# A change to a kernel

A Trainium2 kernel in Tile for eight cores. Each change is traced through the code before it is run; then its result is given, and at the end why.

## The reference

~~~python
import numpy as np
import jax
import jax.numpy as jnp
def _softmax(x, axis=-1):
    return jax.nn.softmax(x, axis=axis)
def _gelu(x):
    return jax.nn.gelu(x, approximate=True)
def _silu(x):
    return jax.nn.silu(x)
def _sigmoid(x):
    return jax.nn.sigmoid(x)
def _layernorm(x, axis=-1, eps=1e-05):
    m = jnp.mean(x, axis=axis, keepdims=True)
    v = jnp.var(x, axis=axis, keepdims=True)
    return (x - m) / jnp.sqrt(v + eps)
def _scatter_add(tgt, idx, src, axis=0):
    return tgt.at[idx].add(src)
def _segment_sum(src, seg, n):
    return jax.ops.segment_sum(src, seg, n)
kernel_name = 'mk_adj_preln_d2_adj_r2_8fb99b'
def setup_float32(seed: int=0):
    np.random.seed(seed)
    _w = jnp.asarray
    def _rec_inputs():
        import jax
        import jax.numpy as jnp
        _gk = jax.random.key(0)
        x = -0.0005963 + 1.001 * jax.random.normal(jax.random.fold_in(_gk, 1), (2048, 256), jnp.float32)
        _a = jax.random.bernoulli(jax.random.fold_in(_gk, 2), 0.0078125, (2048, 2048))
        _af = _a.astype(jnp.float32)
        adj = _af
        return (x, adj)
    x, adj = _rec_inputs()
    def _L0_gnn_setup():
        import jax, jax.numpy as jnp
        import numpy as np
        N = 3072
        D_IN = 256
        D_OUT = 256
        DENSITY = 0.005
        key = jax.random.key(0)
        ks = jax.random.split(key, 12)
        x = jax.random.normal(ks[0], (N, D_IN), dtype=jnp.float32)
        adj_a = (jax.random.uniform(ks[1], (N, N)) < DENSITY).astype(jnp.float32)
        adj_b = (jax.random.uniform(ks[2], (N, N)) < DENSITY).astype(jnp.float32)
        W_sa = jax.random.normal(ks[3], (D_IN, D_OUT), dtype=jnp.float32) * (1.414 / np.sqrt(D_IN + D_OUT))
        a_sa = jax.random.normal(ks[4], (1, 2 * D_OUT), dtype=jnp.float32) * (1.414 / np.sqrt(1 + 2 * D_OUT))
        stdv = 1.0 / np.sqrt(D_OUT)
        W_gcnb = jax.random.uniform(ks[5], (D_IN, D_OUT), minval=-stdv, maxval=stdv, dtype=jnp.float32)
        b_gcnb = jax.random.uniform(ks[6], (D_OUT,), minval=-stdv, maxval=stdv, dtype=jnp.float32)
        s = 1.0 / np.sqrt(2 * D_IN)
        Wa = jax.random.uniform(ks[7], (1, 2 * D_IN), minval=-s, maxval=s, dtype=jnp.float32)
        ba = jax.random.uniform(ks[8], (1,), minval=-s, maxval=s, dtype=jnp.float32)
        Wb = jax.random.uniform(ks[9], (1, 2 * D_IN), minval=-s, maxval=s, dtype=jnp.float32)
        bb = jax.random.uniform(ks[10], (1,), minval=-s, maxval=s, dtype=jnp.float32)
        return {'x': x, 'adj_a': adj_a, 'adj_b': adj_b, 'W_sa': W_sa, 'a_sa': a_sa, 'W_gcnb': W_gcnb, 'b_gcnb': b_gcnb, 'Wa': Wa, 'ba': ba, 'Wb': Wb, 'bb': bb}
    _L0_gnn_all = _L0_gnn_setup()
    _L0_gnn_in = {k: v for k, v in _L0_gnn_all.items() if k in ('W_sa', 'a_sa', 'W_gcnb', 'b_gcnb', 'Wa', 'ba', 'Wb', 'bb')}
    del _L0_gnn_all
    def _L1_gnn_setup():
        import jax, jax.numpy as jnp
        import numpy as np
        N = 4096
        D_IN = 256
        D_OUT = 256
        NEG_BIG = -9000000000000000.0
        key = jax.random.key(0)
        kx, ka, kw, kb, kn, ke = jax.random.split(key, 6)
        x = jax.random.normal(kx, (N, D_IN), dtype=jnp.float32)
        adj = (jax.random.uniform(ka, (N, N)) > 0.9).astype(jnp.float32)
        stdv = 1.0 / np.sqrt(D_OUT)
        weight = jax.random.uniform(kw, (D_IN, D_OUT), minval=-stdv, maxval=stdv, dtype=jnp.float32)
        bias = jax.random.uniform(kb, (D_OUT,), minval=-stdv, maxval=stdv, dtype=jnp.float32)
        node_w = jax.random.uniform(kn, (D_IN, 1), minval=-1.0, maxval=1.0, dtype=jnp.float32)
        stdv_e = 1.0 / np.sqrt(D_IN)
        edge_w = jax.random.uniform(ke, (D_IN, D_IN), minval=-stdv_e, maxval=stdv_e, dtype=jnp.float32)
        return {'x': x, 'adj': adj, 'weight': weight, 'bias': bias, 'node_w': node_w, 'edge_w': edge_w}
    _L1_gnn_all = _L1_gnn_setup()
    _L1_gnn_in = {k: v for k, v in _L1_gnn_all.items() if k in ('weight', 'bias', 'node_w', 'edge_w')}
    del _L1_gnn_all
    return {'x': x, 'adj': adj, 'L0_gnn_W_sa': _L0_gnn_in['W_sa'], 'L0_gnn_a_sa': _L0_gnn_in['a_sa'], 'L0_gnn_W_gcnb': _L0_gnn_in['W_gcnb'], 'L0_gnn_b_gcnb': _L0_gnn_in['b_gcnb'], 'L0_gnn_Wa': _L0_gnn_in['Wa'], 'L0_gnn_ba': _L0_gnn_in['ba'], 'L0_gnn_Wb': _L0_gnn_in['Wb'], 'L0_gnn_bb': _L0_gnn_in['bb'], 'L1_gnn_weight': _L1_gnn_in['weight'], 'L1_gnn_bias': _L1_gnn_in['bias'], 'L1_gnn_node_w': _L1_gnn_in['node_w'], 'L1_gnn_edge_w': _L1_gnn_in['edge_w']}
def reference_float32(x, adj, L0_gnn_W_sa, L0_gnn_a_sa, L0_gnn_W_gcnb, L0_gnn_b_gcnb, L0_gnn_Wa, L0_gnn_ba, L0_gnn_Wb, L0_gnn_bb, L1_gnn_weight, L1_gnn_bias, L1_gnn_node_w, L1_gnn_edge_w):
    import jax
    import jax.numpy as jnp
    def _L0_gnn_ref(x, adj_a, adj_b, W_sa, a_sa, W_gcnb, b_gcnb, Wa, ba, Wb, bb):
        import jax, jax.numpy as jnp
        import numpy as np
        N = 3072
        D_IN = 256
        D_OUT = 256
        DENSITY = 0.005
        type_sum_a = adj_a @ x
        type_sum_b = adj_b @ x
        attn_a = jax.nn.sigmoid(jnp.concatenate([type_sum_a, x], axis=1) @ Wa.T + ba)
        attn_b = jax.nn.sigmoid(jnp.concatenate([type_sum_b, x], axis=1) @ Wb.T + bb)
        h = x @ W_sa
        Hd = h.shape[1]
        s_left = h @ a_sa[0, :Hd]
        s_right = h @ a_sa[0, Hd:]
        scores = s_left[:, None] + s_right[None, :]
        e = jnp.where(adj_a != 0, jnp.exp(-jax.nn.leaky_relu(scores, 0.01)), 0.0)
        attn = e / (jnp.sum(e, axis=1, keepdims=True) + 1e-05)
        x_a = attn @ h
        x_b = adj_b @ (x @ W_gcnb) + b_gcnb
        return jax.nn.sigmoid(attn_a * x_a + attn_b * x_b)
    def _L1_gnn_ref(x, adj, weight, bias, node_w, edge_w):
        import jax, jax.numpy as jnp
        import numpy as np
        N = 4096
        D_IN = 256
        D_OUT = 256
        NEG_BIG = -9000000000000000.0
        node_att = jax.nn.softmax(x @ node_w, axis=0)
        h = x @ edge_w
        e = h @ h.T
        e = jnp.where(adj > 0, e, NEG_BIG)
        edge_att = jax.nn.softmax(e, axis=1)
        combined_att = node_att * edge_att
        support = x @ weight
        output = adj * combined_att @ support
        return output + bias
    h = jnp.maximum(_layernorm(x, axis=-1), 0.0)
    x = x + _L0_gnn_ref(h, adj, adj, L0_gnn_W_sa, L0_gnn_a_sa, L0_gnn_W_gcnb, L0_gnn_b_gcnb, L0_gnn_Wa, L0_gnn_ba, L0_gnn_Wb, L0_gnn_bb)
    h = jnp.maximum(_layernorm(x, axis=-1), 0.0)
    x = x + _L1_gnn_ref(h, adj, L1_gnn_weight, L1_gnn_bias, L1_gnn_node_w, L1_gnn_edge_w)
    return x
_drawn_inputs = setup_float32
def setup_float32(seed=0):
    import zlib
    import numpy as np
    out = dict(_drawn_inputs(seed))
    spreads = {}
    factors = {'L0_gnn_W_sa': 3.599,
     'L0_gnn_a_sa': 61.982,
     'L0_gnn_b_gcnb': 26.481,
     'L0_gnn_Wa': 4.31,
     'L1_gnn_weight': 8.0,
     'L1_gnn_node_w': 8.0,
     'L1_gnn_edge_w': 8.0}
    for name, (base, spread) in spreads.items():
        noise = np.random.default_rng([zlib.crc32(name.encode()), seed]).standard_normal(out[name].shape)
        drawn = base * np.exp(spread * noise) if base else spread * noise
        out[name] = jnp.asarray(drawn.astype(out[name].dtype))
    for name, factor in factors.items():
        out[name] = (out[name] * factor).astype(out[name].dtype)
    return out
def setup_inputs():
    return {k: jnp.asarray(v).astype(jnp.bfloat16) for k, v in setup_float32(0).items()}
def reference(**inputs):
    out = reference_float32(**{k: v.astype(jnp.float32) for k, v in inputs.items()})
    return jax.tree.map(lambda v: v.astype(jnp.bfloat16), out)
~~~

## The kernel

This version passes the check below.

~~~python
from concourse import mybir
from concourse.masks import make_identity
A = mybir.AluOpType
F = mybir.ActivationFunctionType
E = mybir.EngineType
f32 = mybir.dt.float32
bf = mybir.dt.bfloat16
X = mybir.AxisListType.X
NEG = -9000000000000000.0
def input_shard_spec():
    eight = ("core_a", "core_b", "hbm")
    return {"x": (eight, None), "adj": (eight, None)}
def kernel(tc, ins, outs):
    with tc.manual_schedule(engines={E.PE, E.DVE, E.Activation, E.Pool, E.SP}):
        emit(tc, ins, outs)
def emit(tc, ins, outs):
    nc = tc.nc
    out = outs[0]
    V, S, G, T = nc.vector, nc.scalar, nc.gpsimd, nc.tensor
    sp, ac = nc.sync, nc.scalar
    with tc.sbuf_pool(name="sb", bufs=1) as sb, tc.sbuf_pool(name="wk", bufs=2) as wk, tc.psum_pool(
        name="ps", bufs=1
    ) as ps:
        def bank(b, shape, dt, name):
            return ps.tile(list(shape), dt, name=name, offset=2048 * b)
        def late(dma, after):
            tc.add_manual_dep(
                dma.ins,
                after.ins.name,
                mybir.DependencyInfo(mybir.DependencyClass.Sync, mybir.DependencyReason.DATA),
                reason="keep the DMA engines free for the exchange",
            )
        sra = sb.tile([128, 8, 2], f32, name="sra")
        h0a = [sb.tile([128, 8, 256], bf, name=f"h0a{t}") for t in range(2)]
        hwa = [sb.tile([128, 8, 258], bf, name=f"hwa{t}") for t in range(2)]
        kTa = [sb.tile([128, 8, 256], bf, name=f"kTa{t}") for t in range(2)]
        supa = [sb.tile([128, 8, 129], f32, name=f"supa{t}") for t in range(2)]
        oa = [sb.tile([128, 8, 256], bf, name=f"oa{t}") for t in range(2)]
        xb = sb.tile([128, 2, 256], bf, name="xb")
        sp.dma_start(out=xb[:], in_=ins["x"][:, :].rearrange("(t p) d -> p t d", p=128))
        Wsa = sb.tile([128, 2, 256], bf, name="Wsa")
        sp.dma_start(out=Wsa[:], in_=ins["L0_gnn_W_sa"][:, :].rearrange("(k p) h -> p k h", p=128))
        rowA = sb.tile([4, 128], bf, name="rowA")
        sp.dma_start(out=rowA[:], in_=ins["L0_gnn_a_sa"][:, :].rearrange("o (r c) -> (o r) c", c=128))
        adj = sb.tile([128, 2, 2048], bf, name="adj")
        adjv = ins["adj"][:, :].rearrange("(t p) j -> p t j", p=128)
        for h in range(2):
            sp.dma_start(out=adj[:, :, h * 1024 : h * 1024 + 1024], in_=adjv[:, :, h * 1024 : h * 1024 + 1024])
        rowB = sb.tile([10, 128], bf, name="rowB")
        sp.dma_start(out=rowB[0:4, :], in_=ins["L0_gnn_Wa"][:, :].rearrange("o (r c) -> (o r) c", c=128))
        sp.dma_start(out=rowB[4:8, :], in_=ins["L0_gnn_Wb"][:, :].rearrange("o (r c) -> (o r) c", c=128))
        sp.dma_start(out=rowB[8:10, :], in_=ins["L1_gnn_node_w"][:, :].rearrange("(r c) o -> (r o) c", c=128))
        brow = sb.tile([128, 258], bf, name="brow")
        G.memset(brow[:], 0.0)
        row0 = sb.tile([128, 128], bf, name="row0")
        G.memset(row0[:], 0.0)
        G.memset(row0[0:1, :], 1.0)
        sp.dma_start(out=brow[0:1, 0:256], in_=ins["L0_gnn_b_gcnb"][:].unsqueeze(0))
        sp.dma_start(out=brow[0:1, 256:257], in_=ins["L0_gnn_ba"][:].unsqueeze(0))
        sp.dma_start(out=brow[0:1, 257:258], in_=ins["L0_gnn_bb"][:].unsqueeze(0))
        half = sb.tile([128, 2], f32, name="half")
        V.memset(half[:], -0.5)
        ones = sb.tile([128, 128], bf, name="ones")
        V.memset(ones[:], 1.0)
        onesf = sb.tile([128, 128], f32, name="onesf")
        V.memset(onesf[:], 1.0)
        tbl = sb.tile([128, 2], f32, name="tbl")
        S.activation(tbl[:], half[:], F.Exp)
        idn = sb.tile([128, 128], bf, name="idn")
        make_identity(nc, idn[:])
        cc_ctx = tc.collective(
            replica_groups=[list(range(8))],
            shared_outs=[t[:] for t in (sra, *h0a, *hwa, *kTa, *supa, *oa)],
            sems=11,
        )
        with cc_ctx as cc:
            def bcast(i, dst, src):
                inc = cc.remote_dma_broadcast_einops(dst, src, remote_sem=cc.sems[i], repeat="R p f -> S p R f")
                cc.wait_inc(cc.sems[i], inc, acquire=[dst])
                return cc.last_trigger
            def spin(dst, n):
                for _ in range(n):
                    T.matmul(dst, lhsT=ones[:], rhs=ones[:, 0:1].to_broadcast([128, 256]), start=True, stop=True)
            warm = bank(0, [128, 512], f32, "warm")
            spin(warm[:, 0:256], 11)
            st = sb.tile([128, 2, 6], f32, name="st")
            mv = sb.tile([128, 2, 2], f32, name="mv")
            ve = sb.tile([128, 2], f32, name="ve")
            r0 = sb.tile([128, 2], f32, name="r0")
            for t in range(2):
                V.bn_stats(st[:, t], xb[:, t])
            for t in range(2):
                V.bn_aggr(mv[:, t], st[:, t])
            V.tensor_scalar(ve[:], mv[:, :, 1], 1e-5, None, A.add)
            G.tensor_tensor(r0[:], ve[:], half[:], A.pow)
            hc = sb.tile([128, 2, 256], f32, name="hc")
            h0 = sb.tile([128, 2, 256], bf, name="h0")
            for t in range(2):
                V.tensor_scalar(hc[:, t], xb[:, t], mv[:, t, 0:1], 0.0, A.subtract, A.max)
            wtp = [bank(1 + 4 * hk, [128, 256], bf, f"wtp{hk}") for hk in range(2)]
            WsT = sb.tile([128, 2, 256], bf, name="WsT")
            for hk in range(2):
                for dk in range(2):
                    T.transpose(wtp[hk][:, dk * 128 : dk * 128 + 128], Wsa[:, dk, hk * 128 : hk * 128 + 128], idn[:])
                S.copy(WsT[:, hk], wtp[hk][:])
            ctp = bank(2, [128, 4], bf, "ctp")
            T.transpose(ctp[:], rowA[:], idn[0:4, 0:4])
            colA = sb.tile([128, 4], bf, name="colA")
            V.tensor_copy(colA[:], ctp[:])
            spin(warm[:, 0:256], 3)
            wrp = bank(3, [128, 256], f32, "wrp")
            for hk in range(2):
                T.matmul(
                    wrp[:],
                    lhsT=colA[:, 2 + hk : 3 + hk].to_broadcast([128, 128]),
                    rhs=WsT[:, hk],
                    start=hk == 0,
                    stop=hk == 1,
                )
            wlp = bank(6, [128, 2], f32, "wlp")
            for dk in range(2):
                for hk in range(2):
                    T.matmul(
                        wlp[:, dk : dk + 1],
                        lhsT=WsT[:, hk, dk * 128 : dk * 128 + 128],
                        rhs=colA[:, hk : hk + 1],
                        start=hk == 0,
                        stop=hk == 1,
                    )
            adjT = sb.tile([128, 16, 256], bf, name="adjT")
            adp = []
            def adj_tr(q):
                adp.append(bank((4, 1, 6, 7)[q], [128, 4, 256], bf, f"adp{q}"))
                for jj in range(4):
                    J = 2 * (4 * (q % 2) + jj) + q // 2
                    for t in range(2):
                        T.transpose(adp[q][:, jj, t * 128 : t * 128 + 128], adj[:, t, J * 128 : J * 128 + 128], idn[:])
            S.activation(h0[:, 0], hc[:, 0], F.Copy, scale=r0[:, 0:1])
            V.tensor_scalar(h0[:, 1], hc[:, 1], r0[:, 1:2], None, A.mult)
            raw = sb.tile([128, 2], f32, name="raw")
            srm = sb.tile([128, 2], f32, name="srm")
            whi = sb.tile([128, 2], bf, name="whi")
            wlo = sb.tile([128, 2], bf, name="wlo")
            for t in range(2):
                junk = wk.tile([128, 256], f32, name="junk")
                V.tensor_tensor_reduce(junk[:], hc[:, t], wrp[:], 1.0, 0.0, A.mult, A.add, raw[:, t : t + 1])
                if t == 0:
                    V.tensor_copy(whi[:], wlp[:])
            V.tensor_tensor(wlo[:], wlp[:], whi[:], A.subtract)
            V.tensor_tensor(srm[:], raw[:], r0[:], A.mult)
            bcast(0, sra[:], srm[:])
            for t in range(2):
                bcast(1 + t, h0a[t][:], h0[:, t])
            htp = bank(2, [128, 2, 256], bf, "htp")
            for t in (1, 0):
                for k in range(2):
                    T.transpose(htp[:, k, t * 128 : t * 128 + 128], h0[:, t, k * 128 : k * 128 + 128], idn[:])
            hT = sb.tile([128, 2, 256], bf, name="hT")
            S.copy(hT[:], htp[:])
            adj_tr(0)
            slp = bank(5, [128, 256], f32, "slp")
            n = 0
            for k in range(2):
                for w in (whi, wlo):
                    T.matmul(slp[:], lhsT=w[:, k : k + 1].to_broadcast([128, 128]), rhs=hT[:, k], start=n == 0, stop=n == 3)
                    n += 1
            bjo = sb.tile([128, 2], f32, name="bjo")
            S.activation(bjo[:], srm[:], F.Exp, scale=-0.01)
            slb = sb.tile([128, 256], f32, name="slb")
            S.copy(slb[:], slp[:])
            V.tensor_copy(adjT[:, 0:4], adp[0][:])
            hwp = bank(3, [128, 2, 256], f32, "hwp")
            for t in range(2):
                for k in range(2):
                    T.matmul(hwp[:, t], lhsT=hT[:, k, t * 128 : t * 128 + 128], rhs=Wsa[:, k], start=k == 0, stop=k == 1)
            adj_tr(1)
            ctb = bank(0, [128, 10], bf, "ctb")
            colB = sb.tile([128, 10], bf, name="colB")
            T.transpose(ctb[:], rowB[:], idn[0:10, 0:10])
            slc = bank(4, [128, 2], f32, "slc")
            for t in range(2):
                n = 0
                for k in range(2):
                    for w in (whi, wlo):
                        T.matmul(
                            slc[:, t : t + 1],
                            lhsT=hT[:, k, t * 128 : t * 128 + 128],
                            rhs=w[:, k : k + 1],
                            start=n == 0,
                            stop=n == 3,
                        )
                        n += 1
            adj_tr(2)
            adj_tr(3)
            hw = sb.tile([128, 2, 258], bf, name="hw")
            for c in range(2):
                G.tensor_copy(hw[:, :, 256 + c], bjo[:])
            for t in range(2):
                mark = S.activation(hw[:, t, 0:256], hwp[:, t], F.Copy, scale=bjo[:, t : t + 1])
            S.copy(colB[:], ctb[:])
            epb = sb.tile([128, 2], f32, name="epb")
            S.activation(epb[:], slc[:], F.Exp, scale=0.01)
            Wgx = sb.tile([128, 2, 258], bf, name="Wgx")
            late(sp.dma_start(out=Wgx[:, :, 0:256], in_=ins["L0_gnn_W_gcnb"][:, :].rearrange("(k p) h -> p k h", p=128)), mark)
            Ew = sb.tile([128, 2, 256], bf, name="Ew")
            sp.dma_start(out=Ew[:], in_=ins["L1_gnn_edge_w"][:, :].rearrange("(k p) h -> p k h", p=128))
            Wt = sb.tile([128, 2, 256], bf, name="Wt")
            sp.dma_start(out=Wt[:], in_=ins["L1_gnn_weight"][:, :].rearrange("(k p) h -> p k h", p=128))
            biasb = sb.tile([128, 256], bf, name="biasb")
            sp.dma_start(out=biasb[:], in_=ins["L1_gnn_bias"][:].partition_broadcast(128))
            ET = sb.tile([128, 16, 256], bf, name="ET")
            BIG = 1.0e9
            nms, zts = [], []
            def nm_g(g):
                nm = wk.tile([128, 4, 256], bf, name="nm")
                V.tensor_scalar(nm[:], adjT[:, g * 4 : g * 4 + 4], 0.0, BIG, A.is_equal, A.mult)
                nms.append(nm)
                zts.append(wk.tile([128, 4, 256], f32, name="zt", bufs=3))
            def sr_col(g, jj):
                return sra[:, 4 * (g % 2) + jj, g // 2 : g // 2 + 1]
            def z_g(g, lo, hi):
                for jj in range(lo, hi):
                    V.scalar_tensor_tensor(zts[g][:, jj], slb[:], sr_col(g, jj), nms[g][:, jj], A.add, A.max)
            zps = {}
            def z_pool_a(g, jj):
                zps[g] = wk.tile([128, 256], f32, name="zp")
                G.tensor_scalar(zps[g][:], slb[:], sr_col(g, jj), 0.0, A.add, A.max)
            def z_pool_b(g, jj):
                G.tensor_tensor(zts[g][:, jj], zps[g][:], nms[g][:, jj], A.add)
            def exp_g(g, lo=0, hi=4):
                S.activation(ET[:, g * 4 + lo : g * 4 + hi], zts[g][:, lo:hi], F.Exp, scale=-0.99)
            agg = [None, None]
            TT = sb.tile([128, 2, 256], bf, name="TT")
            def t_mm(ti, g):
                t = g // 2
                if g == 0:
                    agg[ti] = bank((0, 3)[ti], [128, 2, 128], f32, f"agg{ti}")
                for rr in range(4):
                    for k in range(2):
                        T.matmul(
                            agg[ti][:, k],
                            lhsT=h0a[t][:, 4 * (g % 2) + rr, k * 128 : k * 128 + 128],
                            rhs=adjT[:, g * 4 + rr, ti * 128 : ti * 128 + 128],
                            start=g == 0 and rr == 0 and k == 0,
                            stop=g == 3 and rr == 3 and k == 1,
                        )
            def t_ev(ti):
                S.copy(TT[:, :, ti * 128 : ti * 128 + 128], agg[ti][:])
            xbps = []
            def xb_bias(t):
                xbp = bank((2, 5)[t], [128, 258], f32, f"xbp{t}")
                xbps.append(xbp)
                T.matmul(xbp[:], lhsT=row0[:], rhs=brow[:], start=True, stop=False)
                for k in range(2):
                    T.matmul(
                        xbp[:, 256:258],
                        lhsT=hT[:, k, t * 128 : t * 128 + 128],
                        rhs=colB[:, 2 + k : 7 + k : 4],
                        start=False,
                        stop=False,
                    )
            xa = [None, None]
            def u_mm(ti, g):
                if g == 0:
                    xa[ti] = bank((1, 4)[ti], [128, 257], f32, f"xa{ti}")
                for rr in range(4):
                    T.matmul(
                        xa[ti][:],
                        lhsT=ET[:, g * 4 + rr, ti * 128 : ti * 128 + 128],
                        rhs=hwa[g // 2][:, 4 * (g % 2) + rr, 0:257],
                        start=g == 0 and rr == 0,
                        stop=g == 3 and rr == 3,
                    )
            def xb_mm(t):
                for k in range(2):
                    T.matmul(xbps[t][:], lhsT=TT[:, k, t * 128 : t * 128 + 128], rhs=Wgx[:, k], start=False, stop=k == 1)
            atts, xbss = [], []
            def att_t(t):
                att = sb.tile([128, 2], f32, name=f"att{t}")
                S.activation(att[:], xbps[t][:, 256:258], F.Tanh, scale=0.5)
                S.activation(att[:], att[:], F.Copy, scale=0.5, bias=0.5)
                atts.append(att)
                xbs = sb.tile([128, 256], f32, name=f"xbs{t}")
                S.activation(xbs[:], xbps[t][:, 0:256], F.Copy, scale=att[:, 1:2])
                xbss.append(xbs)
            nm_g(0)
            z_pool_a(1, 3)
            for t in range(2):
                bcast(3 + 7 * t, hwa[t][:], hw[:, t])
            z_g(0, 0, 1)
            V.tensor_copy(adjT[:, 4:8], adp[1][:])
            z_g(0, 1, 2)
            nm_g(1)
            z_g(0, 2, 4)
            xb_bias(0)
            xb_bias(1)
            t_mm(0, 0)
            t_mm(0, 1)
            z_pool_b(1, 3)
            z_pool_a(2, 3)
            S.copy(adjT[:, 8:12], adp[2][:])
            exp_g(0)
            S.copy(adjT[:, 12:16], adp[3][:])
            z_g(1, 0, 2)
            nm_g(2)
            z_g(1, 2, 3)
            t_mm(1, 0)
            t_mm(1, 1)
            z_pool_b(2, 3)
            z_pool_a(3, 3)
            exp_g(1)
            z_g(2, 0, 2)
            nm_g(3)
            z_g(2, 2, 3)
            t_mm(0, 2)
            t_mm(0, 3)
            z_pool_b(3, 3)
            t_ev(0)
            exp_g(2)
            z_g(3, 0, 3)
            u_mm(0, 0)
            u_mm(0, 1)
            exp_g(3, 0, 2)
            exp_g(3, 2, 4)
            V.tensor_scalar(epb[:], epb[:], 1e-5, None, A.mult)
            for k in range(2):
                V.tensor_copy(Wgx[:, k, 256:258], colB[:, k : 5 + k : 4])
            nmask = sb.tile([128, 2, 2048], bf, name="nmask")
            V.tensor_scalar(nmask[:, 0], adj[:, 0], 0.0, -NEG, A.is_le, A.mult)
            xh = sb.tile([128, 2, 256], f32, name="xh")
            V.tensor_scalar(xh[:], xb[:], 0.5, None, A.add)
            t_mm(1, 2)
            xb_mm(0)
            att_t(0)
            u_mm(0, 2)
            u_mm(0, 3)
            t_mm(1, 3)
            t_ev(1)
            etp = bank(6, [128, 2, 256], bf, "etp")
            for hk in range(2):
                for dk in range(2):
                    T.transpose(etp[:, hk, dk * 128 : dk * 128 + 128], Ew[:, dk, hk * 128 : hk * 128 + 128], idn[:])
            EwT = sb.tile([128, 2, 256], bf, name="EwT")
            u_mm(1, 0)
            u_mm(1, 1)
            xb_mm(1)
            S.copy(EwT[:], etp[:])
            u_mm(1, 2)
            u_mm(1, 3)
            M = sb.tile([128, 2, 256], bf, name="M")
            mps = bank(7, [128, 512], f32, "mps")
            def m_mm():
                for dk in range(2):
                    for hk in range(2):
                        T.matmul(
                            mps[:, dk * 256 : dk * 256 + 256],
                            lhsT=EwT[:, hk, dk * 128 : dk * 128 + 128],
                            rhs=EwT[:, hk],
                            start=hk == 0,
                            stop=hk == 1,
                        )
            x1 = sb.tile([128, 2, 256], f32, name="x1")
            x1b = sb.tile([128, 2, 256], f32, name="x1b")
            lgo = sb.tile([128, 2], f32, name="lgo")
            h1 = sb.tile([128, 2, 256], bf, name="h1")
            h1T = sb.tile([128, 2, 2, 128], bf, name="h1T")
            gT = sb.tile([128, 2, 2, 128], bf, name="gT")
            sup = [sb.tile([128, 129], f32, name=f"sup{t}") for t in range(2)]
            y = sb.tile([128, 2, 256], f32, name="y")
            th = sb.tile([128, 2, 256], f32, name="th")
            st1 = sb.tile([128, 2, 6], f32, name="st1")
            mv1 = sb.tile([128, 2, 2], f32, name="mv1")
            ve1 = sb.tile([128, 2], f32, name="ve1")
            r1 = sb.tile([128, 2], f32, name="r1")
            c1 = sb.tile([128, 2, 256], f32, name="c1")
            ca = sb.tile([128, 2, 2], f32, name="ca")
            def tail_y(t):
                V.scalar_tensor_tensor(y[:, t], xa[t][:, 0:256], ca[:, t, 1:2], xbss[t][:], A.mult, A.add)
                S.activation(th[:, t], y[:, t], F.Tanh, scale=0.5)
            def tail_x(t):
                V.scalar_tensor_tensor(x1[:, t], th[:, t], 0.5, xh[:, t], A.mult, A.add)
            def tail_b(t):
                V.bn_stats(st1[:, t], x1[:, t])
            def tail_a(t):
                V.bn_aggr(mv1[:, t], st1[:, t])
            def tail_v(t):
                V.tensor_scalar(ve1[:, t : t + 1], mv1[:, t, 1:2], 1e-5, None, A.add)
                G.tensor_tensor(r1[:, t : t + 1], ve1[:, t : t + 1], half[:, 0:1], A.pow)
            def tail_m(t):
                V.tensor_scalar(c1[:, t], x1[:, t], mv1[:, t, 0:1], 0.0, A.subtract, A.max)
            def tail_h(t):
                V.tensor_scalar(h1[:, t], c1[:, t], r1[:, t : t + 1], None, A.mult)
                h1p = bank((0, 1)[t], [128, 2, 128], bf, f"h1p{t}")
                for k in range(2):
                    T.transpose(h1p[:, k], h1[:, t, k * 128 : k * 128 + 128], idn[:])
                return h1p
            def tail_t(t, h1p):
                V.tensor_copy(h1T[:, t], h1p[:])
                bcast(4 + t, kTa[t][:], h1T[:, t].rearrange("p k i -> p (k i)"))
            def tail_c(t, i):
                if i == 0:
                    V.tensor_tensor(ca[:, t, 0:1], xa[t][:, 256:257], epb[:, t : t + 1], A.add)
                elif i == 1:
                    V.reciprocal(ca[:, t, 0:1], ca[:, t, 0:1])
                else:
                    V.tensor_tensor(ca[:, t, 1:2], ca[:, t, 0:1], atts[t][:, 0:1], A.mult)
            def tail_g(t):
                gp = bank((3, 4)[t], [128, 2, 128], f32, f"gp{t}")
                for dk in range(2):
                    for k in range(2):
                        T.matmul(gp[:, dk], lhsT=M[:, k, dk * 128 : dk * 128 + 128], rhs=h1T[:, t, k], start=k == 0, stop=k == 1)
                S.activation(gT[:, t], gp[:], F.Copy, scale=-1.0)
            def tail_s(t):
                sup_p = bank(6 + t, [128, 257], f32, f"supp{t}")
                for k in range(2):
                    T.matmul(sup_p[:, 0:256], lhsT=h1T[:, t, k], rhs=Wt[:, k], start=k == 0, stop=k == 1)
                for k in range(2):
                    T.matmul(sup_p[:, 256:257], lhsT=h1T[:, t, k], rhs=colB[:, 8 + k : 9 + k], start=k == 0, stop=k == 1)
                S.copy(sup[t][:, 0:128].bitcast(bf), sup_p[:, 0:256])
                S.copy(sup[t][:, 128:129], sup_p[:, 256:257])
                S.copy(lgo[:, t : t + 1], sup_p[:, 256:257])
            lgo = sb.tile([128, 2], f32, name="lgo")
            idle = bank(2, [128, 512], f32, "idle")
            m_mm()
            for i in range(3):
                tail_c(0, i)
            tail_y(0)
            att_t(1)
            V.tensor_scalar(nmask[:, 1], adj[:, 1], 0.0, -NEG, A.is_le, A.mult)
            tail_x(0)
            tail_b(0)
            S.copy(M[:], mps[:].rearrange("p (k d) -> p k d", k=2))
            tail_a(0)
            tail_v(0)
            tail_m(0)
            tail_c(1, 0)
            tail_c(1, 1)
            spin(idle[:, 0:256], 4)
            hp0 = tail_h(0)
            tail_c(1, 2)
            tail_y(1)
            tail_t(0, hp0)
            tail_x(1)
            tail_b(1)
            spin(idle[:, 0:256], 2)
            tail_a(1)
            tail_v(1)
            tail_m(1)
            tail_g(0)
            tail_s(0)
            bcast(6, supa[0][:], sup[0][:])
            spin(idle[:, 0:256], 8)
            mx = sb.tile([128, 2, 2], f32, name="mx")
            sm = sb.tile([128, 2, 2], f32, name="sm")
            sm2 = sb.tile([128, 1], f32, name="sm2")
            na = sb.tile([128, 2], f32, name="na")
            eps, ems, Ps, pts, PTs = {}, {}, {}, {}, {}
            o_ps = {}
            def l1_e(t, c, part=range(4)):
                if part[0] == 0:
                    eps[t, c] = bank((4, 0)[t], [128, 2, 512], f32, f"ep{t}{c}")
                for i in part:
                    q, k = divmod(i, 2)
                    T.matmul(
                        eps[t, c][:, q],
                        lhsT=gT[:, t, k],
                        rhs=kTa[c][:, q * 4 : q * 4 + 4, k * 128 : k * 128 + 128],
                        start=k == 0,
                        stop=k == 1,
                    )
            def l1_max(t, c):
                em = wk.tile([128, 1024], f32, name="em", bufs=4)
                mk = nmask[:, t].rearrange("p (r u i) -> p r u i", u=2, i=128)[:, :, c]
                V.tensor_tensor_reduce(
                    em[:].rearrange("p (r i) -> p r i", i=128),
                    eps[t, c][:].rearrange("p q (r i) -> p (q r) i", i=128),
                    mk,
                    1.0,
                    3.0e38,
                    A.add,
                    A.min,
                    mx[:, t, c : c + 1],
                )
                ems[t, c] = em
            def l1_exp(t, c, i=0, pieces=1):
                if i == 0:
                    Ps[t, c] = wk.tile([128, 1024], bf, name="P", bufs=4)
                w = 1024 // pieces
                S.activation(
                    Ps[t, c][:, i * w : i * w + w],
                    ems[t, c][:, i * w : i * w + w],
                    F.Exp,
                    scale=-1.0,
                    bias=mx[:, t, c : c + 1],
                    accum_out=sm2[:] if i else sm[:, t, c : c + 1],
                )
            def l1_tr(t, c, lo=0, hi=8):
                if lo == 0:
                    pts[t, c] = bank(2 + t, [128, 8, 128], bf, f"pt{t}{c}")
                for r in range(lo, hi):
                    T.transpose(pts[t, c][:, r], Ps[t, c][:, r * 128 : r * 128 + 128], idn[:])
            def l1_pt(t, c):
                PT = wk.tile([128, 8, 128], bf, name="PT", bufs=4)
                V.tensor_tensor(PT[:], pts[t, c][:], adjT[:, c * 8 : c * 8 + 8, t * 128 : t * 128 + 128], A.mult)
                PTs[t, c] = [PT[:, r] for r in range(8)]
            def l1_last(t, c):
                PTs[t, c] = []
                for h in range(2):
                    pt = bank((3, 4)[h], [128, 4, 128], bf, f"ptl{h}")
                    for r in range(4):
                        T.transpose(pt[:, r], Ps[t, c][:, h * 512 + r * 128 : h * 512 + r * 128 + 128], idn[:])
                    PT = sb.tile([128, 4, 128], bf, name=f"PTl{h}")
                    V.tensor_tensor(PT[:], pt[:], adjT[:, c * 8 + h * 4 : c * 8 + h * 4 + 4, t * 128 : t * 128 + 128], A.mult)
                    PTs[t, c] += [PT[:, r] for r in range(4)]
                    yield
            def l1_av(t, c, lo=0, hi=8):
                if lo == 0:
                    o_ps[t, c] = bank({(0, 0): 6, (1, 0): 7, (0, 1): 5, (1, 1): 1}[t, c], [128, 256], f32, f"ops{t}{c}")
                sv = supa[c][:, :, 0:128].bitcast(bf)
                for r in range(lo, hi):
                    T.matmul(o_ps[t, c][:], lhsT=PTs[t, c][r], rhs=sv[:, r], start=r == 0, stop=r == 7)
            lg = sb.tile([128, 2, 8], f32, name="lg")
            lm = sb.tile([128, 1], f32, name="lm")
            gm = sb.tile([1, 1], f32, name="gm")
            ngm = sb.tile([128, 1], f32, name="ngm")
            le = sb.tile([128, 16], f32, name="le")
            ls = sb.tile([128, 1], f32, name="ls")
            oe = sb.tile([128, 2], f32, name="oe")
            lr = sb.tile([128, 1], f32, name="lr")
            idf = sb.tile([128, 128], f32, name="idf")
            G.tensor_copy(idf[:], idn[:])
            mm = sb.tile([128, 2], f32, name="mm")
            dm = sb.tile([128, 2, 2], f32, name="dm")
            wm = sb.tile([128, 2, 2], f32, name="wm")
            wsu = sb.tile([128, 2, 2], f32, name="wsu")
            den = sb.tile([128, 2], f32, name="den")
            rdn = sb.tile([128, 2], f32, name="rdn")
            wf = sb.tile([128, 2, 2], f32, name="wf")
            accs = {}
            def l1_acc(t):
                w = wf[:, t]
                accs[t] = wk.tile([128, 256], f32, name="acc")
                V.scalar_tensor_tensor(accs[t][:], o_ps[t, 0][:], w[:, 0:1], x1b[:, t], A.mult, A.add)
            def l1_out(t):
                w = wf[:, t]
                ob = wk.tile([128, 256], bf, name="ob")
                V.scalar_tensor_tensor(ob[:], o_ps[t, 1][:], w[:, 1:2], accs[t][:], A.mult, A.add)
                ov = out[:, :].rearrange("(r u p) d -> p r u d", r=8, u=2)
                bcast(8 + t, oa[t][:], ob[:])
                sp.dma_start(out=ov[:, :, t], in_=oa[t][:])
            hp1 = tail_h(1)
            tail_t(1, hp1)
            spin(idle[:, 0:256], 2)
            tail_g(1)
            tail_s(1)
            spin(idle[:, 0:256], 2)
            l1_e(0, 0)
            bcast(7, supa[1][:], sup[1][:])
            for t in range(2):
                G.tensor_tensor(x1b[:, t], x1[:, t], biasb[:], A.add)
            l1_max(0, 0)
            l1_exp(0, 0)
            l1_e(1, 0)
            l1_max(1, 0)
            l1_exp(1, 0)
            l1_e(0, 1)
            l1_max(0, 1)
            l1_exp(0, 1)
            l1_tr(0, 0)
            l1_pt(0, 0)
            l1_e(1, 1)
            l1_av(0, 0)
            l1_tr(1, 0)
            for t in range(2):
                V.tensor_copy(lg[:, t], supa[t][:, :, 128])
            V.reduce_max(lm[:], lg[:].rearrange("p t r -> p (t r)"), X)
            l1_max(1, 1)
            l1_exp(1, 1, 0, 2)
            l1_exp(1, 1, 1, 2)
            lmp = bank(4, [1, 128], f32, "lmp")
            T.transpose(lmp[:], lm[:], idf[:])
            V.tensor_reduce(gm[:], lmp[:], X, A.max, negate=True)
            l1_tr(0, 1)
            l1_pt(1, 0)
            gmp = bank(0, [128, 1], f32, "gmp")
            T.matmul(gmp[:], lhsT=onesf[0:1, :], rhs=gm[:], start=True, stop=True)
            V.tensor_tensor(mm[:], mx[:, :, 0], mx[:, :, 1], A.min)
            l1_pt(0, 1)
            V.tensor_tensor(dm[:], mx[:], mm[:].unsqueeze(2).to_broadcast([128, 2, 2]), A.subtract)
            S.activation(wm[:], dm[:], F.Exp, scale=-1.0)
            V.tensor_copy(ngm[:], gmp[:])
            S.activation(le[:], lg[:].rearrange("p t r -> p (t r)"), F.Exp, bias=ngm[:], accum_out=ls[:])
            S.activation(oe[:], lgo[:], F.Exp, bias=ngm[:])
            last = l1_last(1, 1)
            next(last)
            l1_av(1, 0)
            V.tensor_tensor(sm[:, 1, 1:2], sm[:, 1, 1:2], sm2[:], A.add)
            lsp = bank(0, [128, 1], f32, "lsp")
            T.matmul(lsp[:], lhsT=onesf[:], rhs=ls[:], start=True, stop=True)
            V.tensor_tensor(wsu[:], wm[:], sm[:], A.mult)
            V.tensor_tensor(den[:], wsu[:, :, 0], wsu[:, :, 1], A.add)
            V.reciprocal(den[:], den[:])
            V.tensor_tensor(rdn[:], den[:], oe[:], A.mult)
            next(last)
            l1_av(0, 1)
            l1_av(1, 1)
            V.reciprocal(lr[:], lsp[:])
            V.scalar_tensor_tensor(
                wf[:], wm[:], lr[:], rdn[:].unsqueeze(2).to_broadcast([128, 2, 2]), A.mult, A.mult
            )
            l1_acc(0)
            l1_out(0)
            l1_acc(1)
            l1_out(1)
~~~

## The check

Each version is built for the chip and then run in the instruction-level simulator with its race detector on. The run must end, and the outputs must be finite and agree with the reference within bounds. A version can fail by a data race, a semaphore race, a deadlock, NaN or inf, wrong values, a read of memory that it has not written, or a refusal by the build. The simulator fills memory that was never written with NaN and refuses most reads of bytes that still belong to an earlier tile. Tile gives a tile its slot at its first write; tiles of one tag take their slots in the order in which the code first writes them, while other ready work may be reordered; a deadlock over slots is found when the kernel is built.

## Change 1, to the kernel above

~~~diff
--- before.py
+++ after.py
@@ -373,9 +373,10 @@
             ve1 = sb.tile([128, 2], f32, name="ve1")
             r1 = sb.tile([128, 2], f32, name="r1")
             c1 = sb.tile([128, 2, 256], f32, name="c1")
-            ca = sb.tile([128, 2, 2], f32, name="ca")
+            ca = sb.tile([128, 2], f32, name="ca")
+            ra = sb.tile([128, 2], f32, name="ra")
             def tail_y(t):
-                V.scalar_tensor_tensor(y[:, t], xa[t][:, 0:256], ca[:, t, 1:2], xbss[t][:], A.mult, A.add)
+                V.scalar_tensor_tensor(y[:, t], xa[t][:, 0:256], ca[:, t : t + 1], xbss[t][:], A.mult, A.add)
                 S.activation(th[:, t], y[:, t], F.Tanh, scale=0.5)
             def tail_x(t):
                 V.scalar_tensor_tensor(x1[:, t], th[:, t], 0.5, xh[:, t], A.mult, A.add)
@@ -384,7 +385,7 @@
             def tail_a(t):
                 V.bn_aggr(mv1[:, t], st1[:, t])
             def tail_v(t):
-                V.tensor_scalar(ve1[:, t : t + 1], mv1[:, t, 1:2], 1e-5, None, A.add)
+                G.tensor_scalar(ve1[:, t : t + 1], mv1[:, t, 1:2], 1e-5, None, A.add)
                 G.tensor_tensor(r1[:, t : t + 1], ve1[:, t : t + 1], half[:, 0:1], A.pow)
             def tail_m(t):
                 V.tensor_scalar(c1[:, t], x1[:, t], mv1[:, t, 0:1], 0.0, A.subtract, A.max)
@@ -397,15 +398,12 @@
             def tail_t(t, h1p):
                 V.tensor_copy(h1T[:, t], h1p[:])
                 bcast(4 + t, kTa[t][:], h1T[:, t].rearrange("p k i -> p (k i)"))
-            def tail_c(t, i):
-                if i == 0:
-                    V.tensor_tensor(ca[:, t, 0:1], xa[t][:, 256:257], epb[:, t : t + 1], A.add)
-                elif i == 1:
-                    V.reciprocal(ca[:, t, 0:1], ca[:, t, 0:1])
-                else:
-                    V.tensor_tensor(ca[:, t, 1:2], ca[:, t, 0:1], atts[t][:, 0:1], A.mult)
+            def tail_c(t):
+                V.reciprocal(ra[:, t : t + 1], atts[t][:, 0:1])
+                V.scalar_tensor_tensor(ca[:, t : t + 1], xa[t][:, 256:257], epb[:, t : t + 1], ra[:, t : t + 1], A.add, A.mult)
+                V.reciprocal(ca[:, t : t + 1], ca[:, t : t + 1])
             def tail_g(t):
-                gp = bank((3, 4)[t], [128, 2, 128], f32, f"gp{t}")
+                gp = bank(3, [128, 2, 128], f32, f"gp{t}")
                 for dk in range(2):
                     for k in range(2):
                         T.matmul(gp[:, dk], lhsT=M[:, k, dk * 128 : dk * 128 + 128], rhs=h1T[:, t, k], start=k == 0, stop=k == 1)
@@ -422,8 +420,7 @@
             lgo = sb.tile([128, 2], f32, name="lgo")
             idle = bank(2, [128, 512], f32, "idle")
             m_mm()
-            for i in range(3):
-                tail_c(0, i)
+            tail_c(0)
             tail_y(0)
             att_t(1)
             V.tensor_scalar(nmask[:, 1], adj[:, 1], 0.0, -NEG, A.is_le, A.mult)
@@ -433,11 +430,9 @@
             tail_a(0)
             tail_v(0)
             tail_m(0)
-            tail_c(1, 0)
-            tail_c(1, 1)
             spin(idle[:, 0:256], 4)
             hp0 = tail_h(0)
-            tail_c(1, 2)
+            tail_c(1)
             tail_y(1)
             tail_t(0, hp0)
             tail_x(1)
@@ -550,11 +545,9 @@
                 sp.dma_start(out=ov[:, :, t], in_=oa[t][:])
             hp1 = tail_h(1)
             tail_t(1, hp1)
-            spin(idle[:, 0:256], 2)
+            l1_e(0, 0)
             tail_g(1)
             tail_s(1)
-            spin(idle[:, 0:256], 2)
-            l1_e(0, 0)
             bcast(7, supa[1][:], sup[1][:])
             for t in range(2):
                 G.tensor_tensor(x1b[:, t], x1[:, t], biasb[:], A.add)
@@ -569,45 +562,44 @@
             l1_tr(0, 0)
             l1_pt(0, 0)
             l1_e(1, 1)
-            l1_av(0, 0)
+            for t in range(2):
+                G.tensor_copy(lg[:, t], supa[t][:, :, 128])
             l1_tr(1, 0)
-            for t in range(2):
-                V.tensor_copy(lg[:, t], supa[t][:, :, 128])
-            V.reduce_max(lm[:], lg[:].rearrange("p t r -> p (t r)"), X)
             l1_max(1, 1)
             l1_exp(1, 1, 0, 2)
             l1_exp(1, 1, 1, 2)
+            V.reduce_max(lm[:], lg[:].rearrange("p t r -> p (t r)"), X)
+            l1_av(0, 0)
             lmp = bank(4, [1, 128], f32, "lmp")
             T.transpose(lmp[:], lm[:], idf[:])
+            l1_pt(1, 0)
+            V.tensor_tensor(mm[:], mx[:, :, 0], mx[:, :, 1], A.min)
+            G.tensor_tensor(dm[:], mx[:], mm[:].unsqueeze(2).to_broadcast([128, 2, 2]), A.subtract)
             V.tensor_reduce(gm[:], lmp[:], X, A.max, negate=True)
             l1_tr(0, 1)
-            l1_pt(1, 0)
             gmp = bank(0, [128, 1], f32, "gmp")
             T.matmul(gmp[:], lhsT=onesf[0:1, :], rhs=gm[:], start=True, stop=True)
-            V.tensor_tensor(mm[:], mx[:, :, 0], mx[:, :, 1], A.min)
             l1_pt(0, 1)
-            V.tensor_tensor(dm[:], mx[:], mm[:].unsqueeze(2).to_broadcast([128, 2, 2]), A.subtract)
             S.activation(wm[:], dm[:], F.Exp, scale=-1.0)
-            V.tensor_copy(ngm[:], gmp[:])
+            S.copy(ngm[:], gmp[:])
             S.activation(le[:], lg[:].rearrange("p t r -> p (t r)"), F.Exp, bias=ngm[:], accum_out=ls[:])
             S.activation(oe[:], lgo[:], F.Exp, bias=ngm[:])
             last = l1_last(1, 1)
             next(last)
-            l1_av(1, 0)
-            V.tensor_tensor(sm[:, 1, 1:2], sm[:, 1, 1:2], sm2[:], A.add)
+            l1_av(0, 1)
             lsp = bank(0, [128, 1], f32, "lsp")
             T.matmul(lsp[:], lhsT=onesf[:], rhs=ls[:], start=True, stop=True)
-            V.tensor_tensor(wsu[:], wm[:], sm[:], A.mult)
-            V.tensor_tensor(den[:], wsu[:, :, 0], wsu[:, :, 1], A.add)
-            V.reciprocal(den[:], den[:])
-            V.tensor_tensor(rdn[:], den[:], oe[:], A.mult)
+            G.tensor_tensor(sm[:, 1, 1:2], sm[:, 1, 1:2], sm2[:], A.add)
+            G.tensor_tensor(wsu[:], wm[:], sm[:], A.mult)
+            G.tensor_tensor(den[:], wsu[:, :, 0], wsu[:, :, 1], A.add)
             next(last)
-            l1_av(0, 1)
+            l1_av(1, 0)
             l1_av(1, 1)
             V.reciprocal(lr[:], lsp[:])
-            V.scalar_tensor_tensor(
-                wf[:], wm[:], lr[:], rdn[:].unsqueeze(2).to_broadcast([128, 2, 2]), A.mult, A.mult
-            )
+            V.tensor_scalar(oe[:], oe[:], lr[:], None, A.mult)
+            V.reciprocal(rdn[:], den[:])
+            for t in range(2):
+                V.tensor_scalar(wf[:, t], wm[:, t], oe[:, t : t + 1], rdn[:, t : t + 1], A.mult, A.mult)
             l1_acc(0)
             l1_out(0)
             l1_acc(1)
~~~

### Trace

1. The diff, hunk by hunk.
   - `ca` shrinks to [128,2]; `ra` [128,2] f32 is new; `tail_y` reads `ca[:, t : t + 1]`.
   - `tail_v`: the `ve1` add moves from V to G.
   - `tail_c` becomes reciprocal of `atts`, fused add and multiply, reciprocal. `gp1` moves from bank 4 to bank 3.
   - `tail_c(0)` is one call; `tail_c(1)` runs after `tail_h(0)`.
   - Two idle spins go; `l1_e(0, 0)` (banks 4-5) now precedes `tail_g(1)` and `tail_s(1)`.
   - `lg` copies go to G; `reduce_max`, `l1_av(0,0)`, `l1_pt(1,0)`, `mm`, `dm` change position; `dm` goes to G; `ngm` goes to S.
   - `l1_av(0,1)` (bank 5) and `l1_av(1,0)` (bank 7) swap; the `sm`, `wsu`, `den` chain goes to G; `oe` is scaled in place; `wf` is two `tensor_scalar`.

2. Is the new `ca` the same value? Before: att · 1/(xa256 + epb). Now `ra` = 1/att, `ca` = (xa256 + epb)·`ra`, then its reciprocal: att/(xa256 + epb). Shapes are all [128,1]. The operands are one PSUM tensor (`xa[t][:, 256:257]`), a pointer scalar `epb` and an SBUF tensor `ra`. The Trainium skill's PSUM page allows VectorE at most one tensor input from PSUM, and there is exactly one. Equal algebraically while att is nonzero.

3. Can att be zero? `att` is `0.5*Tanh(0.5*z)+0.5`. In fp32 tanh rounds to -1 near an argument of -9, so z below about -18 gives att = 0, `ra` = inf, product inf (xa256 + epb is positive), and the second reciprocal 0. The final result would be right, but an inf would stand in `ra` and `ca`. z contains about 16 neighbours' relu'd layernorm rows dotted with Wa, whose entries are uniform within ±0.0442·4.31 = ±0.19. The node spread is about 4 to 5, plus a common shift of about 6.4 times the sum of 256 drawn weights, which could be of order ten in either direction. A deep negative shift would reach -18 on some of 2048 rows; a shift that is positive or near zero would not clearly do so. The drawn weights cannot be summed from the page, so this remains a possibility, not a finding.

4. Writers before `tail_c`. `atts[0]` comes from `att_t(0)`, `atts[1]` from `att_t(1)`, issued after `tail_y(0)` and before `tail_c(1)`. `epb` was scaled by 1e-5 earlier. `xa[1]` is completed by `u_mm(1, 3)`. Each name exists at its first read, and `tail_y(1)` follows `tail_c(1)`.

5. Does any G instruction touch PSUM? `mv1`, `ve1`, `supa`, `lg`, `mx`, `mm`, `dm`, `sm`, `sm2`, `wm`, `wsu`, `den` are all `sb` tiles. The PSUM sources `gmp` and `lsp` are read by S and V. No rule is broken here.

6. `l1_e(0, 0)` earlier: bank 4 previously held `xa[1]`, whose last reader is `tail_y(1)`, before it in the text; bank 5 held `xbp1`, last read in `att_t(1)`. `kTa[0]` comes from `bcast(4, ...)` in `tail_t(0)`, which every core issues without needing the later PE work, so no cross-core cycle arises. `gT[:, 0]` was written by `tail_g(0)`.

7. Is bank 3 free for `gp1`? `agg1` was evacuated in `t_ev(1)`, and `gp0` is read by `S.activation(gT[:, 0], ...)`. Later `pt10` goes into bank 3 only at `l1_tr(1, 0)`, after `S.activation(gT[:, 1], ...)`, on which `l1_e(1, 0)` depends. With `gp1` out of bank 4, `eps[0,0]` has no conflict with it. The removed spins only write `idle` in bank 2, which nothing reads.

8. Tail banks in the new order.
   - Bank 6: `supp0` was copied by S; `ops00` follows.
   - Bank 4: `ep01` is read by `l1_max(0, 1)`, then `lmp` is written, read by `V.tensor_reduce(gm...)`, then `ptl1` at the second `next(last)`.
   - Bank 3: `pt10` is read by `l1_pt(1, 0)`, ahead of `ptl0`.
   - Bank 2: `pt00` is read by `l1_pt(0, 0)` ahead of `l1_tr(0, 1)`.
   - Bank 0: `ep11` is read by `l1_max(1, 1)`, then `gmp`, read by `S.copy(ngm...)`, then `lsp`.
   - Bank 5: `ops01` after `ep01`. Bank 7: `ops10` after `supp1`. Bank 1: `ops11` after `ep11`.
   Each successor's first write comes after its predecessor's last reader in the text.

9. Could the queues form a cycle? V: `l1_max(1,1)`, `reduce_max` (needs `lg` from G), `l1_pt(1,0)` (needs `l1_tr(1,0)`, already ahead of `lmp` on PE), `mm`, `gm` (needs PE's `lmp`), `l1_pt(0,1)`. PE: `l1_av(0,0)`, `lmp` (needs `lm`), `l1_tr(0,1)`, `gmp` (needs `gm`). G: `lg` copies (need `supa`), then `dm` (needs `mm`). S: `wm` (needs `dm`), then `ngm` (needs `gmp`). No edge points to a later instruction. `bcast(7, ...)` precedes the `lg` copies, so `supa[1]` has been sent before G can block on it.

10. `supa` on G: `bcast` waits with `acquire=[dst]`, which ties the arrival to the tile. `sra` arrives the same way and is read on both V and G (`z_g`, `z_pool_a`), so the reading engine is not special. The body of `wait_inc` is not shown.

11. G chain: `sm[:, 1, 1:2]` is read after both pieces of `l1_exp(1, 1)`, with piece 1 filling `sm2`. Then come `wsu`, `den`, and V's reciprocal into `rdn`. `wf` = wm·(oe·lr)·(1/den), the old product. The pointer scalars `oe` and `rdn` are both f32, as the skill's scalar-operand rule wants. Tile places the semaphores for the engine changes.

12. `l1_av` order: `l1_av(0,1)` needs `PTs[0,1]` from `l1_pt(0, 1)`, issued before it; `l1_av(1,0)` needs `PTs[1,0]`; `l1_av(1,1)` follows the second `next(last)`, when the list holds eight entries. Tag `PT` has four slots for three tiles.

13. Weighing. No race, cycle, illegal operand or unwritten read was found. The riskiest bank move is `eps[0,0]` ahead of `gp1`, closed by `gp = bank(3, ...)`. The one open point is `V.reciprocal(ra..., atts...)`, where a saturated gate would raise an inf on the way although the result stays right. The expectation is a pass, with E as the alternative.

Verdict before the run: it passes the check (chance of passing: 73 in 100).

### Result

The version produced NaN or inf.

~~~text
concourse.bass_interp.WorkerFailure: Worker process crashed during simulation: 1 (exit code 1), 2 (exit code 1), 3 (exit code 1), 6 (exit code 1), 8 (exit code 1)
Worker 1 raised bass_rust.NonfiniteError: ra_508 has 6 nonfinite elements, 4.6875%
(The other workers' errors are in this exception's `raised`, and on stderr.)
~~~

## Trying a fix

Step 3 found it: `ra_508` is the output of `V.reciprocal(ra[:, t : t + 1], atts[t][:, 0:1])`, and 6 of that column's 128 rows are 4.6875%. The repair must invert only the positive sum and multiply by `atts`, which may be zero.

~~~diff
--- before.py
+++ after.py
@@ -400,7 +400,7 @@
                 bcast(4 + t, kTa[t][:], h1T[:, t].rearrange("p k i -> p (k i)"))
             def tail_c(t):
-                V.reciprocal(ra[:, t : t + 1], atts[t][:, 0:1])
-                V.scalar_tensor_tensor(ca[:, t : t + 1], xa[t][:, 256:257], epb[:, t : t + 1], ra[:, t : t + 1], A.add, A.mult)
-                V.reciprocal(ca[:, t : t + 1], ca[:, t : t + 1])
+                V.tensor_tensor(ra[:, t : t + 1], xa[t][:, 256:257], epb[:, t : t + 1], A.add)
+                V.reciprocal(ra[:, t : t + 1], ra[:, t : t + 1])
+                V.tensor_tensor(ca[:, t : t + 1], ra[:, t : t + 1], atts[t][:, 0:1], A.mult)
             def tail_g(t):
                 gp = bank(3, [128, 2, 128], f32, f"gp{t}")
~~~

The sum of exponentials plus `epb` is positive, so its reciprocal is finite, and a gate of zero now gives `ca` = 0 directly. There are still three Vector instructions, no new tile and one PSUM input. The later moves of the change, which the stopped run never reached, are the remaining risk: the `lg` copies, the Pool chain and the bank order. Steps 8 to 12 found them in order. Chance of passing: 88 in 100.

The patched version passed the check.

The run confirms the cause and that the rest of the change passes with it, though no kept hunk was tested alone; the patched version was not run on a chip. The patch cures the fault. It gives up the fused add and multiply, and keeps the one-call `tail_c`, its later place and the smaller `ca`. "The repair must invert only the positive sum" is too strong: any divisor kept clear of zero has a finite reciprocal. No other reciprocal here needs mending.

## Why change 1 failed

The deciding rule is the check's own: a version fails by NaN or inf, and the run shows that this covers a written intermediate tile. The old `tail_c` only multiplied by `atts[t][:, 0:1]`, so a gate rounded to 0 stayed finite. On a chip the failing version would likely give the same output up to rounding, by IEEE arithmetic that was not run, so likely only the checker objects.

The trace in hindsight. Step 3 found the place and the mechanism, "att = 0, `ra` = inf", and then shelved it: "a possibility, not a finding". Step 13 forecast a pass although the check lists NaN or inf among its failures and nothing on the page exempts an intermediate tile.

Step 3 had the scale of the gate's logit but did not turn it into odds. The common shift is about 6.4 times a sum of 256 weights uniform within ±0.19, whose standard deviation is about 1.8, so shifts of order ten are ordinary; row spread and varying degree add several more. Over 2048 rows, some z below -18 was likely if the shift came out clearly negative, which happens in roughly a third of such draws, and unlikely if it came out near zero or positive. The sign and size need the drawn weights, so a substantial chance of an inf was the most the page gave. With the other risks of a large change on top, the chance of passing should have been put below 73.

The bank and order steps (6 to 9, 12) named no fault, and the patched version passes with those lines.

To carry over. When a change divides by a value it formerly multiplied by, check whether that value can round to exactly zero, as `0.5 * Tanh + 0.5` does; an inf that cancels later still fails a check on intermediate values.
